# Second-half expert gather: rows collected in a double-buffered SBUF tile and added to x by GpSimd

A Trainium2 kernel in raw Bass, reviewed for correctness before it was run.

## The reference

~~~python
import numpy as np
import jax
import jax.numpy as jnp
def _softmax(x, axis=-1):
    return jax.nn.softmax(x, axis=axis)
def _gelu(x):
    return jax.nn.gelu(x, approximate=True)
def _silu(x):
    return jax.nn.silu(x)
def _sigmoid(x):
    return jax.nn.sigmoid(x)
def _layernorm(x, axis=-1, eps=1e-05):
    m = jnp.mean(x, axis=axis, keepdims=True)
    v = jnp.var(x, axis=axis, keepdims=True)
    return (x - m) / jnp.sqrt(v + eps)
def _scatter_add(tgt, idx, src, axis=0):
    return tgt.at[idx].add(src)
def _segment_sum(src, seg, n):
    return jax.ops.segment_sum(src, seg, n)
kernel_name = 'mk_prb_d1_jaxref_r8_150ec5'
def setup_inputs(seed: int=0):
    np.random.seed(seed)
    _w = jnp.asarray
    def _L0_attn_setup():
        import jax, jax.numpy as jnp
        import numpy as np
        B, S, D, H = (2, 128, 128, 16)
        DK = D // H
        DE = D // 8
        SCALE = 1.0 / float(np.sqrt(DK))
        def _reference_tuple_inner(X, Wq, Wk, Wv, Wo, We):
            b, s, d = X.shape
            h, dk = (H, d // H)
            ctx = X @ We.T
            influence = jnp.einsum('bqe,bke->bqk', ctx, ctx)
            def heads(W):
                return (X @ W.T).reshape(b, s, h, dk).transpose(0, 2, 1, 3)
            Q, K, V = (heads(Wq), heads(Wk), heads(Wv))
            scores = jnp.einsum('bhqd,bhkd->bhqk', Q, K) * SCALE + 0.1 * influence[:, None]
            attn = jax.nn.softmax(scores, axis=-1)
            out = jnp.einsum('bhqk,bhkd->bhqd', attn, V)
            out = out.transpose(0, 2, 1, 3).reshape(b, s, d) @ Wo.T
            return (out, attn)
        key = jax.random.key(seed)
        ks = jax.random.split(key, 6)
        p = lambda k, shape: jax.random.normal(k, shape, dtype=jnp.float32) * 0.02
        return {'X': jax.random.normal(ks[0], (B, S, D), dtype=jnp.float32), 'Wq': p(ks[1], (D, D)), 'Wk': p(ks[2], (D, D)), 'Wv': p(ks[3], (D, D)), 'Wo': p(ks[4], (D, D)), 'We': p(ks[5], (DE, D))}
    _L0_attn_in = _L0_attn_setup()
    def _L0_ffn_setup():
        import jax, jax.numpy as jnp
        import numpy as np
        NUM_EXPERTS = 8
        TOP_K = 2
        key = jax.random.key(seed)
        ks = jax.random.split(key, 6)
        B, S, D, F = (2, 256, 128, 512)
        E = NUM_EXPERTS
        sd = 1.0 / np.sqrt(D)
        sf = 1.0 / np.sqrt(F)
        return {'x': jax.random.normal(ks[0], (B, S, D), dtype=jnp.float32), 'gate_w': jax.random.normal(ks[1], (E, D), dtype=jnp.float32) * sd, 'w1': jax.random.uniform(ks[2], (F, E, D), dtype=jnp.float32, minval=-sd, maxval=sd), 'b1': jax.random.uniform(ks[3], (E, F), dtype=jnp.float32, minval=-sd, maxval=sd), 'w2': jax.random.uniform(ks[4], (D, E, F), dtype=jnp.float32, minval=-sf, maxval=sf), 'b2': jax.random.uniform(ks[5], (E, D), dtype=jnp.float32, minval=-sf, maxval=sf)}
    _L0_ffn_in = _L0_ffn_setup()
    _d = {'L0_attn_X': _L0_attn_in['X'], 'L0_attn_Wq': _L0_attn_in['Wq'], 'L0_attn_Wk': _L0_attn_in['Wk'], 'L0_attn_Wv': _L0_attn_in['Wv'], 'L0_attn_Wo': _L0_attn_in['Wo'], 'L0_attn_We': _L0_attn_in['We'], 'L0_ffn_gate_w': _L0_ffn_in['gate_w'], 'L0_ffn_w1': _L0_ffn_in['w1'], 'L0_ffn_b1': _L0_ffn_in['b1'], 'L0_ffn_w2': _L0_ffn_in['w2'], 'L0_ffn_b2': _L0_ffn_in['b2']}
    _x0 = _d['L0_attn_X']
    _d['L0_attn_X'] = jax.random.normal(jax.random.fold_in(jax.random.key(seed), 1), (32, 256, 128), dtype=_x0.dtype)
    del _x0
    return _d
def reference(L0_attn_X, L0_attn_Wq, L0_attn_Wk, L0_attn_Wv, L0_attn_Wo, L0_attn_We, L0_ffn_gate_w, L0_ffn_w1, L0_ffn_b1, L0_ffn_w2, L0_ffn_b2):
    def _L0_attn_ref(X, Wq, Wk, Wv, Wo, We):
        import jax, jax.numpy as jnp
        import numpy as np
        B, S, D, H = (2, 128, 128, 16)
        DK = D // H
        DE = D // 8
        SCALE = 1.0 / float(np.sqrt(DK))
        def _reference_tuple_inner(X, Wq, Wk, Wv, Wo, We):
            b, s, d = X.shape
            h, dk = (H, d // H)
            ctx = X @ We.T
            influence = jnp.einsum('bqe,bke->bqk', ctx, ctx)
            def heads(W):
                return (X @ W.T).reshape(b, s, h, dk).transpose(0, 2, 1, 3)
            Q, K, V = (heads(Wq), heads(Wk), heads(Wv))
            scores = jnp.einsum('bhqd,bhkd->bhqk', Q, K) * SCALE + 0.1 * influence[:, None]
            attn = jax.nn.softmax(scores, axis=-1)
            out = jnp.einsum('bhqk,bhkd->bhqd', attn, V)
            out = out.transpose(0, 2, 1, 3).reshape(b, s, d) @ Wo.T
            return (out, attn)
        return _reference_tuple_inner(X, Wq, Wk, Wv, Wo, We)[0]
    def _L0_ffn_ref(x, gate_w, w1, b1, w2, b2):
        import jax, jax.numpy as jnp
        import numpy as np
        NUM_EXPERTS = 8
        TOP_K = 2
        logits = jnp.einsum('bsd,ed->bse', x, gate_w)
        probs = jax.nn.softmax(logits, axis=-1)
        topk_probs, topk_idx = jax.lax.top_k(probs, TOP_K)
        oh = jax.nn.one_hot(topk_idx, NUM_EXPERTS, dtype=x.dtype)
        h = jnp.einsum('bsd,fed,bske->bskf', x, w1, oh)
        h = h + jnp.take(b1, topk_idx, axis=0)
        h = jax.nn.gelu(h)
        y = jnp.einsum('bskf,def,bske->bskd', h, w2, oh)
        y = y + jnp.take(b2, topk_idx, axis=0)
        out = jnp.sum(y * topk_probs[..., None], axis=-2)
        return out
    x = L0_attn_X
    xn = _layernorm(x, axis=-1)
    x = x + _L0_attn_ref(xn, L0_attn_Wq, L0_attn_Wk, L0_attn_Wv, L0_attn_Wo, L0_attn_We) + _L0_ffn_ref(xn, L0_ffn_gate_w, L0_ffn_w1, L0_ffn_b1, L0_ffn_w2, L0_ffn_b2)
    return x
_drawn_inputs = setup_inputs
def setup_inputs(seed=0):
    import zlib
    import numpy as np
    out = dict(_drawn_inputs(seed))
    spreads = {}
    factors = {'L0_attn_Wq': 8.0,
     'L0_attn_Wk': 8.0,
     'L0_attn_Wv': 8.0,
     'L0_attn_Wo': 8.0,
     'L0_attn_We': 8.0,
     'L0_ffn_b1': 6.983,
     'L0_ffn_b2': 4.924}
    for name, (base, spread) in spreads.items():
        noise = np.random.default_rng([zlib.crc32(name.encode()), seed]).standard_normal(out[name].shape)
        drawn = base * np.exp(spread * noise) if base else spread * noise
        out[name] = jnp.asarray(drawn.astype(out[name].dtype))
    for name, factor in factors.items():
        out[name] = (out[name] * factor).astype(out[name].dtype)
    return out
~~~

## The kernel before

This version passed the check below.

Parts that the change does not touch are left out, as marked.

~~~python
from contextlib import ExitStack
import concourse.bass as bass
from concourse import mybir
F32 = mybir.dt.float32
F16 = mybir.dt.float16
I32 = mybir.dt.int32
U32 = mybir.dt.uint32
ALU = mybir.AluOpType
ACT = mybir.ActivationFunctionType
AX = mybir.AxisListType
P = 128
D = 128
B = 32
S = 256
H = 16
DK = D // H
DE = D // 8
NE = 8
FF = 512
FC = FF // P
NT = B * S // P
EPS = 1e-5
SLOT = 256
ET = -(-(2 * B * S) // SLOT) + NE
NA = 8
VB = 272
DIGIT = 3
ROWS = 3 * DK + 3 * DE
WCH = 1024
WS = 2.0 ** 8
FS = 2.0 ** 10
SCALE = DK ** -0.5
CTX = (0.1 / SCALE) ** 0.5
RW = 2 * D + 2
LAG = 2
ZROWS = 9
RANGES = ((0, 16), (16, 32), (32, 64))
START = 4
HALF = B // 2
NW = 3 * D + 32
CQ, CK, CV, CE, CG = 0, D, 2 * D, 3 * D, 3 * D + DE
TERMS = ((0, 0), (0, 1), (1, 0))
# ... lines 43 to 48 left out
def attention_flags(k, b0):
    first, last = (0, HALF - 1) if b0 == 0 else (b0, B - 1)
    ahead = {"p": 3, "l": 2, "m": 1}
    return {s: first + (ahead.get(s, 0) if b0 else 0) <= k + off <= last + (0 if b0 else ahead.get(s, 0))
            for s, off in (("p", 3), ("l", 2), ("m", 1), ("x", 0), ("o", -1), ("c", -2))}
ALL = dict.fromkeys("plmxoc", True)
def attention_steps(eng, b0, body):
    for k in range(b0 if b0 else -1, b0 + 2):
        body(Step(k // 2, k % 2), attention_flags(k, b0), k)
    with eng.Fori(b0 // 2 + 1, b0 // 2 + HALF // 2 - 2, 1) as half:
        for r in range(2):
            body(Step(half, r), ALL, None)
    for k in range(b0 + HALF - 4, b0 + HALF + 2):
        body(Step(k // 2, k % 2), attention_flags(k, b0), k)
def expert_steps(body, expert_of=lambda t: None, first=-1, last=ET, e=None):
    for t in range(first, last + 1):
        e, e_before = (expert_of(t) if 0 <= t < ET else None), e
        body(t // 4, t % 4, t + 1 < ET, 0 <= t < ET, t >= 1, e, e_before)
    return e
# ... lines 68 to 76 left out
def build(nc, X, Wsmall, Wo, W12, B1, B2, out):
    with ExitStack() as ctx:
        def sb(name, shape, dt):
            return ctx.enter_context(nc.sbuf_tensor(name, shape, dt))
        def sem(name):
            return ctx.enter_context(nc.semaphore(name))
        slots_x = nc.dram_tensor("slots_x", [ET * SLOT, RW // 2], F32, kind="Internal").ap()
        slots_y = nc.dram_tensor("slots_y", [ET * SLOT, D], F32, kind="Internal").ap()
        qk_dram = nc.dram_tensor("qk_dram", [2, 3 * DK, H * 2 * S], F16, kind="Internal").ap()
        ctx_dram = nc.dram_tensor("ctx_dram", [2, B // 2, 2 * DE, 6 * S], F16, kind="Internal").ap()
# ... lines 87 to 96 left out
        A = sb("A", [P, NA, 2, S], F32)
        V = sb("V", [P, 2, 4 * VB], F32)
        O = sb("O", [P, 2, 2, S], F32)
# ... lines 100 to 118 left out
        prob = sb("prob", [P, NT], F32)
        pos = [sb(f"pos{i}", [P, NT], U32) for i in range(2)]
        picked = sb("picked", [P, NT * NE], F16)
        cnt8 = sb("cnt8", [P, 4, NE], F32)
# ... lines 123 to 132 left out
        def temp(n, dt=F32):
            cols = n * (2 if dt == F32 else 1)
            taken[0] += cols
            v = early[:, taken[0] - cols:taken[0]]
            return v.bitcast(F32) if dt == F32 else v
        xn32 = [temp(4 * D).rearrange("p (j d) -> p j d", d=D) for _ in range(4)]
        ws_stage = temp(NW)
        L, Dl, Ex, Ta, Tb, Tc = (temp(NT * NE).rearrange("p (t e) -> p t e", e=NE) for _ in range(6))
        sel0, sel1, score = (temp(NT * NE, F16).rearrange("p (t e) -> p t e", e=NE) for _ in range(3))
        earlier = temp(NT * NE, F16)[0:NT, :].rearrange("p (t e) -> p t e", e=NE)
        best, second, top = (temp(NT) for _ in range(3))
        sel = (sel0, sel1)
        passed = temp(NE)
        tile_of = temp(2, F16)
        assert taken[0] <= 4 * NE * FF
        free = rows[:, :, :].rearrange("p t d -> p (t d)")
        at = [0]
        def carve(n, dt):
            v = free[:, at[0]:at[0] + n * (2 if dt == F32 else 1)]
            at[0] += n * (2 if dt == F32 else 1)
            return v.bitcast(F32) if dt == F32 else v
        rows_p = rows[:, :, 0:2].bitcast(F32)[:, :, 0]
        xr32 = [carve(RW, F32).rearrange("p (s c) -> p s c", s=2) for _ in range(4)]
        xr = [v.bitcast(F16) for v in xr32]
        xt = [carve(2 * SLOT, F16).rearrange("p (a s) -> p a s", a=2) for _ in range(2)]
        h32 = [carve(FC * SLOT, F32).rearrange("p (f s) -> p f s", f=FC) for _ in range(2)]
        hp = [carve(2 * FC * SLOT, F16).rearrange("p (a f s) -> p a f s", a=2, f=FC) for _ in range(2)]
        ye = [carve(2 * D, F32).rearrange("p (s d) -> p s d", s=2) for _ in range(4)]
        b2 = carve(NE * D, F32)
        assert at[0] <= NT * RW
        MX = [ctx.enter_context(nc.psum_tensor(f"mx{i}", [P, 1024], F32)) for i in range(2)]
        bank = [w[:, 512 * i:512 * i + 512] for w in MX for i in range(2)]
        bank += [ctx.enter_context(nc.psum_tensor(f"bank{i}", [P, 512], F32)) for i in range(4, 8)]
        EX, PV, MISC = bank[4:6], bank[6], bank[7]
        def head_values(par, c, g, i):
            at_ = VB * (2 * c + g % 2) - 16 * (g % 2) + 32 * (4 * (g // 2) + i)
            return V[:, par, at_:at_ + 32]
        s_x = [sem(f"s_x{q}") for q in range(4)]
        s_ws, s_small, s_wst, s_b2 = sem("s_ws"), sem("s_small"), sem("s_wst"), sem("s_b2")
        s_xn, s_xa, s_whi, s_wlo, s_cntr, s_earlier, s_place = (sem(n) for n in ("s_xn", "s_xa", "s_whi", "s_wlo", "s_cntr", "s_earlier", "s_place"))
        s_wsc = sem("s_wsc")
        s_te, s_tile = sem("s_te"), sem("s_tile")
        s_pd, s_prob, s_prob1 = sem("s_pd"), sem("s_prob"), sem("s_prob1")
        s_const, s_zero, s_post = sem("s_const"), sem("s_zero"), sem("s_post")
        s_hiw, s_low = sem("s_hiw"), sem("s_low")
        s_d, s_var, s_sd, s_rstd, s_hi, s_rows, s_tr, s_xt, s_gate = (sem(n) for n in ("s_d", "s_var", "s_sd", "s_rstd", "s_hi", "s_rows", "s_tr", "s_xt", "s_gate"))
        s_sub, s_exp8, s_m, s_cnt, s_routed, s_scat = (sem(n) for n in ("s_sub", "s_exp8", "s_m", "s_cnt", "s_routed", "s_scat"))
        s_qk, s_hq, s_lq, s_cx, s_ch, s_cl, s_v, s_vc = (sem(n) for n in ("s_qk", "s_hq", "s_lq", "s_cx", "s_ch", "s_cl", "s_v", "s_vc"))
        s_wr = [sem(f"s_wr{i}") for i in range(2)]
        s_st = [[sem(f"s_st{i}_{g}") for g in range(2)] for i in range(2)]
        s_mr = [[sem(f"s_mr{i}_{a}") for a in range(2)] for i in range(2)]
        s_mx, s_red, s_mt = (sem(n) for n in ("s_mx", "s_red", "s_mt"))
        s_ex, s_xp, s_pv, s_pe = (sem(n) for n in ("s_ex", "s_xp", "s_pv", "s_pe"))
        s_ot, s_rd, s_on, s_oT, s_oTe, s_wo, s_acc = (sem(n) for n in ("s_ot", "s_rd", "s_on", "s_oT", "s_oTe", "s_wo", "s_acc"))
        s_xr = [sem(f"s_xr{i}") for i in range(4)]
        s_ft, s_fx, s_fu, s_fg, s_fh, s_fl, s_fd, s_fy = (sem(n) for n in ("s_ft", "s_fx", "s_fu", "s_fg", "s_fh", "s_fl", "s_fd", "s_fy"))
        s_sp, s_yp = sem("s_sp"), sem("s_yp")
        s_ys = [sem(f"s_ys{i}") for i in range(4)]
        s_yg = [sem(f"s_yg{i}") for i in range(4)]
        s_cw = [sem(f"s_cw{i}") for i in range(4)]
        s_out = sem("s_out")
        block = ctx.enter_context(nc.Block())
        NCONST, NPOST, NPROB, NRANK = 32, 5, 3, 12
        NG = NT // 4
        NCH = 2 * NE * FF // WCH
        def high_chunk(s, k, first_half):
            if not first_half or s.r == 0 or (k is not None and k not in (1, *range(HALF - 4, HALF))):
                return None
            return s.half
        def low_chunk(s, k, first_half):
            if not first_half or s.r == 1 or (k is not None and k not in range(HALF - 4, HALF)):
                return None
            return s.half - 1
        def clear(eng, n0, n1):
            dst = slots_x.rearrange("(p n r) c -> p n (r c)", p=P, r=ZROWS)[:, n0:n1]
            eng.dma_start(dst, zeros.unsqueeze(1).to_broadcast([P, n1 - n0, ZROWS * RW // 2])).then_inc(s_zero, 16)
        @block.sync
        def _(sp):
            sp.dma_start(ws_stage, Wsmall).then_inc(s_ws, 16)
            for q, sm in enumerate(s_x):
                n = slice(q * NT // 4, (q + 1) * NT // 4)
                sp.dma_start(x[:, n, :], X.rearrange("(t p) d -> p t d", p=P)[:, n, :]).then_inc(sm, 16)
            sp.dma_start(wo[:, :], Wo).then_inc(s_small, 16)
            sp.dma_start(b1[:, :], B1).then_inc(s_small, 16)
# ... lines 217 to 225 left out
            def load(half2, par2, g):
                heads = slice(8 * g, 8 * g + 8)
                c = ctx_dram[par2, half2:half2 + 1, 0:DE] if isinstance(half2, int) else ctx_dram[par2, bass.ds(half2, 1), 0:DE]
                c = c.rearrange("o c (n t) -> (o c n) t", n=3)
                sp.dma_start(stack[3 * DK:ROWS, par2, heads, :, :], c.unsqueeze(1).to_broadcast([3 * DE, 8, 2 * S])).then_inc(s_st[par2][g], 16)
                sp.wait_ge(s_wr[par2], 64 * (half2 + 1))
                sp.dma_start(stack[0:3 * DK, par2, heads, :, :], qk_dram[par2, :, 16 * g * S:16 * (g + 1) * S].rearrange("r (h c) -> r h c", h=8)).then_inc(s_st[par2][g], 16)
            def write(par3, n_hq, n_lq):
                q = qk_dram[par3]
                part = 2 * S * P
                sp.wait_ge(s_hq, n_hq)
                sp.dma_start(bass.AP(q.tensor, q.offset + part, [[2 * S, P], [S, 2], [1, S]]), hi_qk[:, :, :]).then_inc(s_wr[par3], 16)
                sp.dma_start(bass.AP(q.tensor, q.offset, [[2 * S, P], [2 * part + S, 2], [1, S]]), hi_qk[:, :, :]).then_inc(s_wr[par3], 16)
                sp.wait_ge(s_lq, n_lq)
                for side in range(2):
                    sp.dma_start(bass.AP(q.tensor, q.offset + (S if side else 2 * part), [[2 * S, P], [1, S]]), lo_qk[:, side, :]).then_inc(s_wr[par3], 16)
            write(0, 1, 1)
            clear(sp, 8, 10)
# ... lines 244 to 257 left out
            xs = slots_x.rearrange("(n s p) c -> n p s c", s=2, p=P)
            ys = slots_y.rearrange("(n s p) d -> n p s d", s=2, p=P)
            def fetch(n):
                if n >= 4:
                    sp.wait_ge(s_ft, n - 3)
                    sp.wait_ge(s_sp, n - 3)
                sp.dma_start(xr32[n % 4], xs[n]).then_inc(s_xr[n % 4], 16)
            def attend(s, f, k, first_half=True):
# ... lines 266 to 272 left out
                for g in range(2):
# ... lines 274 to 278 left out
                    if f["l"]:
                        if k is None or k >= 0:
                            sp.wait_ge(s_ex, 16 * b + 8 * g + 8)
                        load(half2, par2, g)
                    if f["m"]:
                        shift_rows(g, b1_, par1)
                    if g == 0 and f["p"]:
                        n_hq, n_lq, n_st = (v if isinstance(v, int) else sp.to_reg(v) for v in (b3_ + 1, b3_ + 1, 32 * half3))
                        if k is None or b3_ >= 2:
                            for h in range(2):
                                sp.wait_ge(s_st[par3][h], n_st)
                        write(par3, n_hq, n_lq)
                c = low_chunk(s, k, first_half)
                if c is not None:
                    sp.wait_ge(s_wlo, 2 * c + 2)
                    src = W12[:, (c + 1) * WCH:(c + 2) * WCH] if isinstance(c, int) else W12[:, bass.ds((c + 1) * WCH, WCH)]
                    sp.dma_start(w_stage[:, :], src).then_inc(s_wst, 16)
            attention_steps(sp, 0, attend)
            def expert(quad, r, a, b, c, e, e_before):
                t = 4 * quad + r
                if a and 4 <= t + 3 < ET:
                    fetch(t + 3)
                if c and (not isinstance(t, int) or t >= 2):
                    store(t - 2, (r - 2) % 4)
            def store(n, buf):
                sp.wait_ge(s_yp, n + 1)
                dst = ys[n] if isinstance(n, int) else ys[bass.ds(n, 1)].rearrange("n p s d -> (n p) s d")
                sp.dma_start(dst, ye[buf]).then_inc(s_ys[buf], 16)
            expert_steps(expert)
            store(ET - 1, (ET - 1) % 4)
            out_v = out.rearrange("(n s p) d -> n p s d", s=2, p=P)
            def attend_store(s, f, k):
                attend(s, f, k, False)
                if f["c"]:
                    b = s.at(-2)[0]
                    n_yg, n_acc = (v if isinstance(v, int) else sp.to_reg(v) for v in (32 * (b - HALF + 1), b + 1))
                    for q in range(2):
                        sp.wait_ge(s_yg[2 + q], n_yg)
                    sp.wait_ge(s_acc, n_acc)
                    for n in (b - HALF, b):
                        if isinstance(n, int):
                            sp.dma_start(out_v[n], x[:, 2 * n:2 * n + 2, :]).then_inc(s_out, 16)
                        else:
                            sp.dma_start(out_v[bass.ds(n, 1)].rearrange("n p s d -> (n p) s d"), x[:, bass.ds(2 * n, 2), :]).then_inc(s_out, 16)
            attention_steps(sp, HALF, attend_store)
            sp.wait_ge(s_out, 16 * B)
        @block.gpsimd
        def _(pool):
            c = [0]
            def const(ins, wait=False):
                c[0] += 1
                ins.then_inc(s_const, 1)
                if wait:
                    pool.wait_ge(s_const, c[0])
            const(pool.memset(ident[:, :], 0.0))
            const(pool.memset(ident16[:, :], 0.0))
            const(pool.memset(before[:, :], 1.0))
            const(pool.memset(ones16[:, :], 1.0), wait=True)
            for m in (ident, ident16):
                const(pool.affine_select(out=m[:, :], in_=m[:, :], compare_op=ALU.not_equal, fill=1.0, base=0,
                                         pattern=[[-1, P]], channel_multiplier=1))
            const(pool.affine_select(out=before[:, :], in_=before[:, :], compare_op=ALU.is_gt, fill=0.0, base=0,
                                     pattern=[[1, P]], channel_multiplier=-1))
            const(pool.iota(tile_no[:, :], pattern=[[0, 1]], base=0, channel_multiplier=1))
            const(pool.memset(digits[:, :], 0.0), wait=True)
            const(pool.tensor_copy(tile_t[:, :], tile_no[:, :]))
# ... lines 345 to 369 left out
            def sum_experts(out_, v, into):
                link(pool.tensor_tensor(into[:, :, 0:4], v[:, :, 0:4], v[:, :, 4:8], ALU.add))
                link(pool.tensor_tensor(into[:, :, 0:2], into[:, :, 0:2], into[:, :, 2:4], ALU.add))
                link(pool.tensor_tensor(out_, into[:, :, 0], into[:, :, 1], ALU.add))
            for g in range(NG):
                for i, (t0, t1) in enumerate(RANGES):
# ... lines 376 to 387 left out
            tiles, upto, before_, start_ = (cnt8[:, i, :] for i in range(4))
            link(pool.tensor_scalar(tiles, upto, SLOT / 2 - 0.5, 1 / SLOT, ALU.add, ALU.mult))
            link(pool.tensor_scalar(tiles, tiles, 2.0 ** 23, None, ALU.add))
            link(pool.tensor_scalar(tiles, tiles, -2.0 ** 23, None, ALU.add))
            link(pool.tensor_tensor(lower[:, :, :], lower[:, :, :], tiles.unsqueeze(1).to_broadcast([P, NE, NE]), ALU.mult))
            sum_experts(before_, lower, lower)
            link(pool.tensor_scalar(start_, before_, float(SLOT), None, ALU.mult))
            link(pool.tensor_tensor(upto, before_, tiles, ALU.add))
            assert chain[0] == NRANK
            link(pool.tensor_tensor(Ta, Ta, start_.unsqueeze(1).to_broadcast([P, NT, NE]), ALU.add))
            def places(j, into):
                link(pool.tensor_tensor(into, Ta, sel[j], ALU.mult))
                sum_experts(tmp[2 + j][:, :], into, into)
                pool.tensor_copy(pos[j][:, :], tmp[2 + j][:, :]).then_inc(s_place, 1)
                pool.wait_ge(s_place, j + 1)
            def low_half(c, h):
# ... lines 404 to 410 left out
            for j in range(2):
                for t in range(NT):
# ... lines 413 to 415 left out
                    if j == 1 and t == 0:
                        pool.wait_ge(s_scat, 16 * NT)
                        pool.tensor_copy(rows_p, prob[:, :]).then_inc(s_prob1, 1)
                        pool.wait_ge(s_prob1, 1)
                    pool.indirect_dma_start(slots_x, bass.IndirectOffsetOnAxis(pos[j][:, t:t + 1], 0), rows[:, t, :].bitcast(F32), None).then_inc(s_scat, 16)
                    if n == 3:
                        places(1, Tc)
                    c_lo, h_lo = n_low // 2, n_low % 2
                    if c_lo < NCH - 1 and n_ex >= 16 * (2 * c_lo + 2) + 8 + 3 * h_lo:
                        low_half(c_lo, h_lo)
                        n_low += 1
            assert n_low == 2 * (NCH - 1)
            def weigh(n):
                pool.wait_ge(s_sp, n + 1)
                pool.wait_ge(s_fy, n + 1)
                for h in range(2):
                    ins = pool.tensor_scalar(ye[n % 4][:, h, :], ye[n % 4][:, h, :], slot_p[:, n % 4, h:h + 1], None, ALU.mult)
                ins.then_inc(s_yp, 1)
            for n in range(ET):
                pool.wait_ge(s_xr[n % 4], 16 * (n // 4 + 1))
                if n >= 4:
                    pool.wait_ge(s_yp, n - 3)
                pool.tensor_copy(slot_p[:, n % 4, :], xr32[n % 4][:, :, 0]).then_inc(s_sp, 1)
                if n >= 3:
                    weigh(n - 3)
            for n in range(ET - 3, ET):
                weigh(n)
            for sm in s_ys:
                pool.wait_ge(sm, 16 * (ET // 4))
            for n in range(HALF):
                for m in range(8):
                    j, i = m // 4, m % 4
                    t = 2 * (n + HALF) + i if i < 2 else 2 * n + i - 2
                    pool.wait_ge(s_ex, min(16 * (HALF + n) + 2 * (m + LAG) + 2, 16 * B))
                    if 2 * n + j:
                        pool.wait_ge(s_yg[i], 32 * n + 16 * j)
                    pool.indirect_dma_start(x[:, t, :], None, slots_y, bass.IndirectOffsetOnAxis(pos[j][:, t:t + 1], 0), compute_op=ALU.add).then_inc(s_yg[i], 16)
        @block.scalar
        def _(act):
            act.wait_ge(s_const, 5)
            act.activation(probe[:, :], ones16[0:1, 0:1], ACT.Sqrt)
            act.wait_ge(s_ws, 16)
            act.activation(ws[:, 0, :], ws_stage, ACT.Copy, scale=WS).then_inc(s_hiw, 1)
            act.wait_ge(s_const, NCONST)
            def root(h):
                half = slice(*RANGES[h])
                act.wait_ge(s_var, h + 1)
                act.activation(tmp[1][:, half], tmp[0][:, half], ACT.Sqrt).then_inc(s_sd, 1)
            def project_hi(b):
                act.wait_ge(s_qk, b + 1)
                if b:
                    act.wait_ge(s_wr[1 - b % 2], 64)
                act.activation(hi_qk[:, :, :].rearrange("p a t -> p (a t)"), MISC[:, :], ACT.Copy, scale=1 / WS).then_inc(s_hq, 1)
            def context_hi(r):
                act.wait_ge(s_cx, r + 1)
                act.activation(part_c[r][:, 1, :], bank[5][:, :], ACT.Copy, scale=CTX / WS).then_inc(s_ch, 1)
            def normalise(g):
                for i, (t0, t1) in enumerate(RANGES):
                    if 4 * g == t0:
                        act.wait_ge(s_rstd, i + 1)
                if g >= 4:
                    act.wait_ge(s_rows, g - 3)
                for j in (2, 3):
                    t = 4 * g + j
# ... lines 480 to 506 left out
            def attend(s, f, k, first_half=True):
# ... lines 508 to 512 left out
                for u in range(8):
# ... lines 514 to 521 left out
                    if (u == 1 and f["o"]) or (u == 5 and f["x"]):
                        bb, pp, gg = (bo, paro, 1) if u == 1 else (b, par, 0)
                        act.wait_ge(s_pv, 4 * bb + 2 * gg + 2)
                        if k is None or bb >= 2:
                            act.wait_ge(s_ot, bb - 1)
                        act.activation(O[:, pp, gg, :], PV[:, 0:S], ACT.Copy).then_inc(s_pe, 1)
# ... lines 528 to 538 left out
                    if u == 1 and f["p"]:
                        act.wait_ge(s_qk, b3_ + 1)
                        if k is None or b3_ >= 1:
                            act.wait_ge(s_wr[1 - par3], 64 * (s.at(2)[2] + 1))
                        act.activation(hi_qk[:, :, :].rearrange("p a t -> p (a t)"), MISC[:, :], ACT.Copy, scale=1 / WS).then_inc(s_hq, 1)
# ... lines 544 to 548 left out
                    if u == 3 and f["m"]:
                        act.wait_ge(s_v, b1_ + 1)
                        if k is None or b1_ >= 2:
                            act.wait_ge(s_pv, 4 * b1_ - 4)
                        act.activation(V[:, par1, :].rearrange("p (n j) -> p n j", n=4)[:, :, 0:256].rearrange("p n (j d) -> p n j d", d=32)[:, :, :, 0:DK],
                                       MISC[:, 0:S].rearrange("p (n j d) -> p n j d", n=4, d=DK), ACT.Copy, scale=1 / WS).then_inc(s_vc, 1)
                    if u == 2 and c_lo is not None:
                        act.activation(w_stage[:, :], w_stage[:, :], ACT.Copy, scale=FS).then_inc(s_wsc, 1)
                    if k == 1 and u == 6:
                        act.wait_ge(s_routed, 2)
                        act.wait_ge(s_place, 2)
                    if u == 6 and ch is not None:
                        act.wait_ge(s_wst, 16 * (ch + 1))
                        dst = w12[:, 0, ch * WCH:(ch + 1) * WCH] if isinstance(ch, int) else w12[:, 0, bass.ds(ch * WCH, WCH)]
                        act.activation(dst, w_stage[:, :], ACT.Copy, scale=FS).then_inc(s_whi, 1)
                    if u == 7 and f["o"]:
                        act.wait_ge(s_oT, bo + 1)
                        if k is None or bo >= 1:
                            act.wait_ge(s_wo, bo)
                        act.activation(oT[:, :], MISC[:, 0:2 * P], ACT.Copy).then_inc(s_oTe, 1)
            attention_steps(act, 0, attend)
            def expert(quad, r, a, b, c, e, e_before):
# ... lines 571 to 573 left out
                if b:
                    if not isinstance(t, int) or t >= 2:
                        act.wait_ge(s_fl, 2 * t - 2)
                    for fc in range(FC):
                        if fc == 2 and a:
                            turned_tokens(t + 1)
                        act.wait_ge(s_fu, 4 * t + fc + 1)
                        act.activation(h32[r % 2][:, fc, :], bank[fc][:, 0:SLOT], ACT.Gelu_apprx_tanh, bias=b1[:, bass.ds(e + fc, 1)], scale=1 / FS).then_inc(s_fg, 1)
            expert_steps(expert, experts.of, 0)
            attention_steps(act, HALF, lambda s, f, k: attend(s, f, k, False))
        @block.vector
        def _(dve):
# ... lines 586 to 601 left out
            def spread(h):
# ... lines 603 to 605 left out
                dve.wait_ge(s_d, chain[0])
                for out_, a, b_, op in ((t1, st[:, :, 1], st[:, :, 4], ALU.add), (t2, st[:, :, 1], st[:, :, 4], ALU.subtract), (t3, st[:, :, 2], st[:, :, 5], ALU.add)):
                    ins = dve.tensor_tensor(out_, a, b_, op)
                link(ins)
                dve.tensor_scalar(mean[:, half], t1, 0.5, None, ALU.mult)
                dve.tensor_tensor(t2, t2, t2, ALU.mult)
                link(dve.tensor_scalar(t3, t3, 1.0 / D, EPS, ALU.mult, ALU.add))
                dve.scalar_tensor_tensor(out=t0, in0=t2, scalar=0.25, in1=t3, op0=ALU.mult, op1=ALU.add).then_inc(s_var, 1)
                dve.wait_ge(s_var, h + 1)
            def scale(h):
# ... lines 616 to 620 left out
                link(dve.tensor_tensor(t3, t3, t0, ALU.mult))
                link(dve.tensor_scalar(t3, t3, -0.5, 1.5, ALU.mult, ALU.add))
                link(dve.tensor_tensor(rstd[:, half], t2, t3, ALU.mult))
                dve.scalar_tensor_tensor(out=shift[:, half], in0=mean[:, half], scalar=-1.0, in1=rstd[:, half], op0=ALU.mult, op1=ALU.mult).then_inc(s_rstd, 1)
# ... lines 625 to 642 left out
            def route(h):
# ... lines 644 to 654 left out
                link(dve.tensor_tensor(sel0_, score_, each(best, half), ALU.is_equal))
                link(dve.scalar_tensor_tensor(out=L_, in0=sel0_, scalar=-3.0e38, in1=Dl_, op0=ALU.mult, op1=ALU.add))
                link(dve.tensor_reduce(second[:, half], L_, AX.X, ALU.max))
                dve.tensor_tensor(Tb_, L_, each(second, half), ALU.subtract).then_inc(s_sub, 1)
# ... lines 659 to 661 left out
                link(dve.tensor_tensor(sel1_, score_, each(best, half), ALU.is_equal))
                dve.tensor_tensor(picked[:, :].rearrange("p (t e) -> p t e", e=NE)[:, half, :], sel0_, sel1_, ALU.add).then_inc(s_m, 1)
            measure(0)
            spread(0)
# ... lines 666 to 702 left out
            def tile_experts():
                dve.wait_ge(s_pd, NRANK)
                link(dve.tensor_scalar(passed[:, 0:NE - 1], cnt8[:, 1, 0:NE - 1], tile_t[:, 0:1], None, ALU.is_le))
                link(dve.tensor_reduce(passed[:, NE - 1:NE], passed[:, 0:NE - 1], AX.X, ALU.add))
                dve.tensor_copy(tile_of[:, 0:1], passed[:, NE - 1:NE]).then_inc(s_te, 1)
            def tile_words():
                dve.wait_ge(s_tile, 1)
                for i, unit in enumerate((FF, FC)):
                    dve.tensor_scalar(tile_e[:, i, :], MISC[0:1, 0:ET // 4], float(unit), None, ALU.mult).then_inc(s_routed, 1)
            c_rd = 0
            experts = Experts(nc, dve, tile_e[0:1, 1, :], FC)
            def attend(s, f, k, first_half=True):
                b, par, half = s.at(0)
                b1_, par1, half1 = s.at(1)
                for u in range(8):
                    if first_half and (k, u) in ((HALF, 2), (HALF, 6), (HALF + 1, 2)):
                        experts.load({(HALF, 2): 3, (HALF, 6): 12}.get((k, u), ET // 4))
                    if k == -1 and u == 6:
                        prefix()
                    if k == 0 and u == 0:
                        counted()
                    if k == 0 and u == 2:
                        probs()
                    if k == 0 and u == 4:
                        tile_experts()
                    if k == 0 and u == 7:
                        tile_words()
                    if u == 1 and f["c"]:
                        bc = s.at(-2)[0]
                        if not first_half:
                            for q in range(2):
                                dve.wait_ge(s_yg[q], 32 * (bc - HALF + 1))
                        dve.wait_ge(s_wo, bc + 1)
                        xs_ = x[:, 2 * bc:2 * bc + 2, :] if isinstance(bc, int) else x[:, bass.ds(2 * bc, 2), :]
                        dve.tensor_tensor(xs_, xs_, MISC[:, S:2 * S].rearrange("p (q d) -> p q d", q=2), ALU.add).then_inc(s_acc, 1)
                    if f["m"]:
                        g, qt = u // 2, u % 2
                        a = g // 2
                        dve.wait_ge(s_mx, 8 * b1_ + u + 1)
                        dve.tensor_reduce(mx[:, a, 8 * qt + 4 * (g % 2):8 * qt + 4 * (g % 2) + 4], MX[u % 2][:, :].rearrange("q (h k) -> q h k", h=4), AX.X, ALU.max).then_inc(s_red, 1)
                        if u in (3, 7):
                            dve.wait_ge(s_red, 8 * b1_ + 4 * a + 4)
                            if k is None or b1_ >= 2:
                                dve.wait_ge(s_mr[par1][a], 32 * half1)
                            for i in range(4):
                                ins = dve.transpose(mT[:, par1, a, 32 * i:32 * i + 32], mx[32 * i:32 * i + 32, a, :])
                            ins.then_inc(s_mt, 1)
                    if u == 2 and f["p"]:
                        b3_ = s.at(3)[0]
                        dve.wait_ge(s_hq, b3_ + 1)
                        dve.scalar_tensor_tensor(out=lo_qk[:, :, :].rearrange("p a t -> p (a t)"), in0=MISC[:, :], scalar=1 / WS,
                                                 in1=hi_qk[:, :, :].rearrange("p a t -> p (a t)"), op0=ALU.mult, op1=ALU.subtract).then_inc(s_lq, 1)
                    if u == 5 and f["o"]:
                        bo = s.at(-1)[0]
                        dve.wait_ge(s_ot, bo + 1)
                        v = MISC[:, :].rearrange("q (h r) -> q h r", r=16)
                        dve.reciprocal(rden[:, :], v[:, :, DK]).then_inc(s_rd, 1)
                        dve.wait_ge(s_rd, bo + 1 + c_rd)
                        if k is None or bo >= 1:
                            dve.wait_ge(s_oT, bo)
                        dve.tensor_tensor(o_n[:, :, :, :].rearrange("p q h d -> p (q h) d"), v[:, :, 0:DK], rden[:, :].unsqueeze(2).to_broadcast([P, 2 * H, DK]), ALU.mult).then_inc(s_on, 1)
# ... lines 764 to 768 left out
            def expert(quad, r, a, b, c, e, e_before):
                t = 4 * quad + r
                static = isinstance(t, int)
                if b:
                    par = r % 2
# ... lines 774 to 781 left out
                if c:
# ... lines 783 to 786 left out
                    dve.scalar_tensor_tensor(out=ye[(r - 1) % 4], in0=bank[6 + par][:, 0:2 * D].rearrange("p (s d) -> p s d", s=2), scalar=1 / FS,
                                             in1=b2[:, bass.ds(e_before * (D // FC), D)].unsqueeze(1).to_broadcast([P, 2, D]), op0=ALU.mult, op1=ALU.add).then_inc(s_fy, 1)
            dve.wait_ge(s_post, NPOST)
            attention_steps(dve, 0, attend)
# ... lines 791 to 794 left out
        def _(pe):
            pe.wait_ge(s_const, NCONST)
            pe.wait_ge(s_low, 1)
            def xcols(part, b, n=S, o=0):
                return xT[:, part, b * S + o:b * S + o + n] if isinstance(b, int) else xT[:, part, bass.ds(b * S + o, n)]
            def project(b):
                for side, col in ((0, CQ), (1, CK)):
# ... lines 802 to 813 left out
            for g in range(NG + 2):
# ... lines 815 to 822 left out
                if g >= 2:
                    pe.wait_ge(s_xt, 2 * g - 2)
                    for t in range(4 * g - 8, 4 * g - 4):
                        for n, (pa, pb) in enumerate(((0, 0), (0, 1), (1, 0))):
                            mm = pe.matmul(bank[4 if t < NT // 2 else 6][:, t % (NT // 2) * NE:(t % (NT // 2) + 1) * NE], xT[:, pa, t * P:(t + 1) * P], ws[:, pb, CG:CG + NE], start=(n == 0), stop=(n == 2))
                    mm.then_inc(s_gate, 1)
                if g in (2, 6):
# ... lines 830 to 834 left out
            def drained(u, s, f, k):
                def readers(u, off, f):
                    n = lambda o: s.at(off + o)[0]
                    return {0: f["c"] and (s_acc, n(-2) + 1), 1: f["p"] and (s_lq, n(3) + 1), 3: f["m"] and (s_vc, n(1) + 1),
                            5: f["o"] and (s_on, n(-1) + 1), 7: f["o"] and (s_oTe, n(-1) + 1)}[u]
                off, order = 0, (0, 1, 3, 5, 7)
                at_ = order.index(u) - 1
                while True:
                    if at_ < 0:
                        at_ += 5
                        off -= 1
                        if k is not None:
                            if off < -2:
                                return
                            f = attention_flags(k + off, HALF * phase[0])
                    got = readers(order[at_], off, f)
                    if got:
                        sm, v = got
                        if not isinstance(v, int) or v > 0:
                            pe.wait_ge(sm, v)
                        return
# ... lines 856 to 859 left out
            def attend(s, f, k):
# ... lines 861 to 864 left out
                def values(bb, pp, g):
                    gg, e = g // 2, g % 2
                    pe.wait_ge(s_xp, 16 * bb + 4 * g + 4)
                    if g == 0:
                        pe.wait_ge(s_vc, bb + 1)
                    if e == 0 and (not isinstance(bb, int) or 2 * bb + gg >= 1):
                        pe.wait_ge(s_pe, 2 * bb + gg)
                    for c in range(2):
# ... lines 873 to 1016 left out
def kernel(L0_attn_X, L0_attn_Wq, L0_attn_Wk, L0_attn_Wv, L0_attn_Wo, L0_attn_We, L0_ffn_gate_w, L0_ffn_w1, L0_ffn_b1, L0_ffn_w2, L0_ffn_b2):
# ... lines 1018 to 1035 left out
    ins = [nc.dram_tensor(n, list(a.shape), mybir.dt.from_np(a.dtype), kind="ExternalInput").ap() for n, a in arrays.items()]
    out = nc.dram_tensor("out_rows", [B * S, D], F32, kind="ExternalOutput").ap()
# ... lines 1038 to 1041 left out
~~~

## The change

The combine step used to gather both expert outputs of each token straight into `x` with accumulating indirect DMAs. The new version gathers the first expert's rows into a small double-buffered tile `ye2`, which reuses SBUF left free after the expert phase. It accumulates the second expert's rows there, and one GpSimd `tensor_tensor` per trip adds four token tiles to `x`. A new counter `s_sum` tells the Vector engine that a pair of tiles is ready. The add for trip n-1 is issued in the middle of trip n, so the gathers of one buffer overlap the add from the other.

~~~diff
--- before.py
+++ after.py
@@ -158,8 +158,9 @@
         h32 = [carve(FC * SLOT, F32).rearrange("p (f s) -> p f s", f=FC) for _ in range(2)]
         hp = [carve(2 * FC * SLOT, F16).rearrange("p (a f s) -> p a f s", a=2, f=FC) for _ in range(2)]
         ye = [carve(2 * D, F32).rearrange("p (s d) -> p s d", s=2) for _ in range(4)]
         b2 = carve(NE * D, F32)
+        ye2 = [free[:, 8 * D * i:8 * D * (i + 1)].bitcast(F32).rearrange("p (t d) -> p t d", t=4) for i in range(2)]
         assert at[0] <= NT * RW
         MX = [ctx.enter_context(nc.psum_tensor(f"mx{i}", [P, 1024], F32)) for i in range(2)]
         bank = [w[:, 512 * i:512 * i + 512] for w in MX for i in range(2)]
         bank += [ctx.enter_context(nc.psum_tensor(f"bank{i}", [P, 512], F32)) for i in range(4, 8)]
@@ -185,9 +186,9 @@
         s_ex, s_xp, s_pv, s_pe = (sem(n) for n in ("s_ex", "s_xp", "s_pv", "s_pe"))
         s_ot, s_rd, s_on, s_oT, s_oTe, s_wo, s_acc = (sem(n) for n in ("s_ot", "s_rd", "s_on", "s_oT", "s_oTe", "s_wo", "s_acc"))
         s_xr = [sem(f"s_xr{i}") for i in range(4)]
         s_ft, s_fx, s_fu, s_fg, s_fh, s_fl, s_fd, s_fy = (sem(n) for n in ("s_ft", "s_fx", "s_fu", "s_fg", "s_fh", "s_fl", "s_fd", "s_fy"))
-        s_sp, s_yp = sem("s_sp"), sem("s_yp")
+        s_sp, s_yp, s_sum = sem("s_sp"), sem("s_yp"), sem("s_sum")
         s_ys = [sem(f"s_ys{i}") for i in range(4)]
         s_yg = [sem(f"s_yg{i}") for i in range(4)]
         s_cw = [sem(f"s_cw{i}") for i in range(4)]
         s_out = sem("s_out")
@@ -310,12 +311,9 @@
             def attend_store(s, f, k):
                 attend(s, f, k, False)
                 if f["c"]:
                     b = s.at(-2)[0]
-                    n_yg, n_acc = (v if isinstance(v, int) else sp.to_reg(v) for v in (32 * (b - HALF + 1), b + 1))
-                    for q in range(2):
-                        sp.wait_ge(s_yg[2 + q], n_yg)
-                    sp.wait_ge(s_acc, n_acc)
+                    sp.wait_ge(s_acc, b + 1 if isinstance(b, int) else sp.to_reg(b + 1))
                     for n in (b - HALF, b):
                         if isinstance(n, int):
                             sp.dma_start(out_v[n], x[:, 2 * n:2 * n + 2, :]).then_inc(s_out, 16)
                         else:
@@ -441,16 +439,30 @@
             for n in range(ET - 3, ET):
                 weigh(n)
             for sm in s_ys:
                 pool.wait_ge(sm, 16 * (ET // 4))
+            halves = x[:, :, :].rearrange("p (h t) d -> p h t d", h=2)
+            def add_experts(n):
+                for i in range(4):
+                    pool.wait_ge(s_yg[i], 32 * n + 32)
+                pair = halves[:, :, 2 * n:2 * n + 2, :]
+                pool.tensor_tensor(pair, pair, ye2[n % 2].rearrange("p (h t) d -> p h t d", h=2), ALU.add).then_inc(s_sum, 1)
             for n in range(HALF):
                 for m in range(8):
                     j, i = m // 4, m % 4
-                    t = 2 * (n + HALF) + i if i < 2 else 2 * n + i - 2
+                    t = 2 * n + i if i < 2 else 2 * (n + HALF) + i - 2
                     pool.wait_ge(s_ex, min(16 * (HALF + n) + 2 * (m + LAG) + 2, 16 * B))
-                    if 2 * n + j:
-                        pool.wait_ge(s_yg[i], 32 * n + 16 * j)
-                    pool.indirect_dma_start(x[:, t, :], None, slots_y, bass.IndirectOffsetOnAxis(pos[j][:, t:t + 1], 0), compute_op=ALU.add).then_inc(s_yg[i], 16)
+                    where = bass.IndirectOffsetOnAxis(pos[j][:, t:t + 1], 0)
+                    if j == 0:
+                        if n >= 2:
+                            pool.wait_ge(s_sum, n - 1)
+                        pool.indirect_dma_start(ye2[n % 2][:, i, :], None, slots_y, where).then_inc(s_yg[i], 16)
+                    else:
+                        pool.wait_ge(s_yg[i], 32 * n + 16)
+                        pool.indirect_dma_start(ye2[n % 2][:, i, :], None, slots_y, where, compute_op=ALU.add).then_inc(s_yg[i], 16)
+                    if m == 2 and n:
+                        add_experts(n - 1)
+            add_experts(HALF - 1)
         @block.scalar
         def _(act):
             act.wait_ge(s_const, 5)
             act.activation(probe[:, :], ones16[0:1, 0:1], ACT.Sqrt)
@@ -729,10 +741,9 @@
                         tile_words()
                     if u == 1 and f["c"]:
                         bc = s.at(-2)[0]
                         if not first_half:
-                            for q in range(2):
-                                dve.wait_ge(s_yg[q], 32 * (bc - HALF + 1))
+                            dve.wait_ge(s_sum, bc - HALF + 1)
                         dve.wait_ge(s_wo, bc + 1)
                         xs_ = x[:, 2 * bc:2 * bc + 2, :] if isinstance(bc, int) else x[:, bass.ds(2 * bc, 2), :]
                         dve.tensor_tensor(xs_, xs_, MISC[:, S:2 * S].rearrange("p (q d) -> p q d", q=2), ALU.add).then_inc(s_acc, 1)
                     if f["m"]:
~~~

## The check

The check is the build for the chip, then a run in the instruction-level simulator with its race detector on. The run must end, and the outputs must be finite and agree with the reference within bounds. The ways it can end:

A. it passes
B. a data race: two accesses to the same memory (SBUF, PSUM or DRAM) that nothing orders, a PSUM bank conflict among them
C. a semaphore race: a wait that different increments can meet, or an increment or clear that is not ordered with a wait and can change what the wait sees
D. deadlock or hang: instructions wait on each other for ever, whether the build finds the cycle, the simulator stops, or the run times out
E. NaN or inf turns up in an output or on the way
F. wrong values: finite, but they differ from the reference by more than the check allows
G. a read of memory that was never written or still holds another tile's data, or an access out of bounds
H. the build refuses the kernel: no space, an operand or instruction that the hardware rules do not allow, or a check of the builder such as low-precision accumulation
I. the chip stops the program with an error

## The review, before the run

**`s_yg[i]`, the least trusted place.** Each trip n raises `s_yg[i]` by 32: 16 from the plain gather (j=0) and 16 from the accumulating gather (j=1).

The old code ran `if 2*n + j: pool.wait_ge(s_yg[i], 32 * n + 16 * j)` before every issue. At most one DMA per semaphore was therefore in flight. The new j=0 branch waits only for `s_sum`, and only when `n >= 2`. `s_sum >= n - 1` proves that `add_experts(n - 2)` ended, so it covers `s_yg` up to 32(n-1). It says nothing about trip n-1's j=1 DMA.

With n=1 and i=0:
- After trip 0's j=0 gather, the wait of 16 is met. The j=1 DMA is then issued and would bring the count to 32.
- Trip 1, m=0 issues another gather with `.then_inc(s_yg[0], 16)` and no wait on `s_yg[0]`.
- At m=2, `add_experts(0)` runs `pool.wait_ge(s_yg[i], 32 * n + 32)`, which is 32. Increments worth 48 have been issued by then.

The step from 16 to 32 can come from the old DMA, the new DMA, or a mixture of the two. The Trainium skill's DMA page says the sixteen engines post their increments separately, DMAs on one queue are not ordered in completion, and each in-flight slot needs its own semaphore.

The same holds for i=0, 1 and 2 in every trip n≥1. For i=3, trip n's gather is issued after the add, so that wait covers everything issued. The `s_ex` waits pace issue against PE but order no DMA completion. If the wait passes early, `tensor_tensor` reads `ye2` without its second expert.

The j=1 wait for `32 * n + 16` equals everything issued on that semaphore, so it is sound by itself. The last `add_experts(HALF - 1)` waits for 512, also the total.

**`ye2` storage: safe.** Two buffers of 1024 fp16 columns cover `free[:, 0:2048]`. The four `xr32` buffers take 4·516 = 2064 columns, so only they are overlaid. GpSimd has waited for every `s_xr` and `s_sp`. It has also waited for all `s_ys` at 16·18, which lie behind `s_fy` and thus behind the PE transposes.

**`ye2` reuse: safe.** Trip n overwrites the buffer read by `add_experts(n-2)`, and `s_sum >= n-1` covers that read.

**`x`: safe.** The tile mapping agrees: i=0,1 is tile 2n+i and i=2,3 is 2(n+16)+i-2. `halves[:, :, 2n:2n+2, :]` selects the same four tiles. DVE adds to second-half tiles after `dve.wait_ge(s_sum, bc - HALF + 1)`. SP stores both halves after `s_acc`, which follows that wait, so dropping SP's `s_yg` waits loses nothing. DVE's first-phase adds precede the expert chain that GpSimd has already waited for.

**Deadlock: none found.** DVE's `c` stage for batch b is at step b+2. It needs `add_experts(b-16)`, reached once `s_ex` is 16(b+1)+10, which belongs to step b+1. PE at step b+1 needs only `s_acc` of batch b-1. The largest in-loop threshold for an add is 506, and the final one is clamped to 512, which PE reaches.

**Shapes and build: safe.** The add has at most three free dimensions, is fp32 throughout and stays in SBUF. The indirect gather has the same form as before, with or without `compute_op`. One more semaphore is within the 256 on the core, of which some are reserved.

**Numerics and uninitialised reads: safe.** The j=0 gather writes all of each `ye2` tile before j=1 accumulates. Only the order of the fp32 additions changes.

A detector that assumed in-order completion on GpSimd's queue could let this through. The old j=0 wait had no data reason, since each n touches other tiles of `x`. That suggests it was there to keep one DMA per semaphore in flight.

Chances: A 17%, B 9%, C 67%, D 2%, E 0.5%, F 2%, G 1%, H 1%, I 0.5%.

Forecast: C.

## The result

The version failed with a semaphore race.

~~~text
SemaphoreRace: Pool (I-2258) waits for semaphore $192 s_yg0 >= 32, which can be met by Pool (I-2228) (incremented it to 32) and also by Pool (I-2247) (incremented it to 48): on hardware the wait may pass after either.
~~~

## The repair

A later version passed the same check. Against the failing version:

~~~diff
--- before.py
+++ after.py
@@ -183,19 +183,19 @@
         s_st = [[sem(f"s_st{i}_{g}") for g in range(2)] for i in range(2)]
         s_mr = [[sem(f"s_mr{i}_{a}") for a in range(2)] for i in range(2)]
         s_mx, s_red, s_mt = (sem(n) for n in ("s_mx", "s_red", "s_mt"))
         s_ex, s_xp, s_pv, s_pe = (sem(n) for n in ("s_ex", "s_xp", "s_pv", "s_pe"))
         s_ot, s_rd, s_on, s_oT, s_oTe, s_wo, s_acc = (sem(n) for n in ("s_ot", "s_rd", "s_on", "s_oT", "s_oTe", "s_wo", "s_acc"))
         s_xr = [sem(f"s_xr{i}") for i in range(4)]
         s_ft, s_fx, s_fu, s_fg, s_fh, s_fl, s_fd, s_fy = (sem(n) for n in ("s_ft", "s_fx", "s_fu", "s_fg", "s_fh", "s_fl", "s_fd", "s_fy"))
         s_sp, s_yp, s_sum = sem("s_sp"), sem("s_yp"), sem("s_sum")
         s_ys = [sem(f"s_ys{i}") for i in range(4)]
-        s_yg = [sem(f"s_yg{i}") for i in range(4)]
+        s_yg = [[sem(f"s_yg{r}_{i}") for i in range(4)] for r in range(2)]
         s_cw = [sem(f"s_cw{i}") for i in range(4)]
         s_out = sem("s_out")
         block = ctx.enter_context(nc.Block())
         NCONST, NPOST, NPROB, NRANK = 32, 5, 3, 12
         NG = NT // 4
         NCH = 2 * NE * FF // WCH
         def high_chunk(s, k, first_half):
             if not first_half or s.r == 0 or (k is not None and k not in (1, *range(HALF - 4, HALF))):
                 return None
@@ -437,34 +437,34 @@
                 if n >= 3:
                     weigh(n - 3)
             for n in range(ET - 3, ET):
                 weigh(n)
             for sm in s_ys:
                 pool.wait_ge(sm, 16 * (ET // 4))
             halves = x[:, :, :].rearrange("p (h t) d -> p h t d", h=2)
             def add_experts(n):
                 for i in range(4):
-                    pool.wait_ge(s_yg[i], 32 * n + 32)
+                    pool.wait_ge(s_yg[n % 2][i], 32 * (n // 2) + 32)
                 pair = halves[:, :, 2 * n:2 * n + 2, :]
                 pool.tensor_tensor(pair, pair, ye2[n % 2].rearrange("p (h t) d -> p h t d", h=2), ALU.add).then_inc(s_sum, 1)
             for n in range(HALF):
                 for m in range(8):
                     j, i = m // 4, m % 4
                     t = 2 * n + i if i < 2 else 2 * (n + HALF) + i - 2
                     pool.wait_ge(s_ex, min(16 * (HALF + n) + 2 * (m + LAG) + 2, 16 * B))
                     where = bass.IndirectOffsetOnAxis(pos[j][:, t:t + 1], 0)
                     if j == 0:
                         if n >= 2:
                             pool.wait_ge(s_sum, n - 1)
-                        pool.indirect_dma_start(ye2[n % 2][:, i, :], None, slots_y, where).then_inc(s_yg[i], 16)
+                        pool.indirect_dma_start(ye2[n % 2][:, i, :], None, slots_y, where).then_inc(s_yg[n % 2][i], 16)
                     else:
-                        pool.wait_ge(s_yg[i], 32 * n + 16)
-                        pool.indirect_dma_start(ye2[n % 2][:, i, :], None, slots_y, where, compute_op=ALU.add).then_inc(s_yg[i], 16)
+                        pool.wait_ge(s_yg[n % 2][i], 32 * (n // 2) + 16)
+                        pool.indirect_dma_start(ye2[n % 2][:, i, :], None, slots_y, where, compute_op=ALU.add).then_inc(s_yg[n % 2][i], 16)
                     if m == 2 and n:
                         add_experts(n - 1)
             add_experts(HALF - 1)
         @block.scalar
         def _(act):
             act.wait_ge(s_const, 5)
             act.activation(probe[:, :], ones16[0:1, 0:1], ACT.Sqrt)
             act.wait_ge(s_ws, 16)
             act.activation(ws[:, 0, :], ws_stage, ACT.Copy, scale=WS).then_inc(s_hiw, 1)
~~~

## Why

The fault is the j=0 gather for i=0, 1 and 2 in each trip after trip 0: it is issued before any wait shows that the previous trip's last DMA on the semaphore it raises has landed. The old code ran `pool.wait_ge(s_yg[i], 32 * n + 16 * j)` before every indirect DMA but the very first on each `s_yg[i]`. No two DMAs on one semaphore were then in flight together. The new j=0 branch has only `if n >= 2: pool.wait_ge(s_sum, n - 1)`, and then `pool.indirect_dma_start(ye2[n % 2][:, i, :], None, slots_y, where).then_inc(s_yg[i], 16)`.

The tool's numbers can be counted out for `s_yg[0]`:

- Trip 0, m=0 (j=0): the plain gather raises it to 16.
- Trip 0, m=4 (j=1): after the wait for 16, the accumulating gather raises it to 32. This is I-2228, which "incremented it to 32".
- Trip 1, m=0 (j=0): another plain gather, with no wait on `s_yg[0]` or `s_sum`, raises it to 48. This is I-2247.
- Trip 1, m=2: `add_experts(0)` waits with `pool.wait_ge(s_yg[i], 32 * n + 32)`, that is for 32. This is I-2258. The j=1 waits ask for 32n+16 and never for 32, so no other wait on this semaphore fits.

When that wait is reached, increments worth 48 have been issued. A count of 32 can therefore come from trip 0's second gather or from increments of trip 1's first, as the message says.

For n >= 2 the `s_sum` wait does not help. `s_sum >= n - 1` shows that `add_experts(n - 2)` ended, and that call covered `s_yg[i]` up to 32(n-1). Trip n-1's accumulating gather may still be running.

By the code, i=1 and i=2 have the same fault. For i=2 the gather at m=2 is issued just before `if m == 2 and n: add_experts(n - 1)`. For i=3 the gather comes after that call, which waits for everything issued so far on `s_yg[3]`. The tool names only the first case, so the others rest on counting.

The repair makes the semaphores `s_yg[n % 2][i]`, one set for each `ye2` buffer. Trip n-1 and trip n now count on different semaphores. The same semaphore is next raised in trip n+2, behind `pool.wait_ge(s_sum, n - 1)` taken at n+2, that is `s_sum >= n+1`. That needs `add_experts(n)`, which has waited for every increment so far.

The thresholds follow. Through trip n a parity has seen n//2 + 1 trips of 32, so the add waits for `32 * (n // 2) + 32` and the j=1 gather for `32 * (n // 2) + 16`. Each equals all that has been issued on that semaphore, so the ambiguity is cured and not merely hidden from the check. The wait on `s_sum`, there to protect reuse of `ye2`, now also orders reuse of the semaphore.

The mapping of `t`, the overlay of `ye2`, the Vector engine's `s_sum` wait and SP's dropped `s_yg` waits are unchanged in the passing version and have no part in the failure.

A smaller repair would be to put `pool.wait_ge(s_yg[i], 32 * n)` before the j=0 gather for n >= 1. It should remove the race at the cost of holding that gather until the previous trip's second gather has landed (not run).

The run does not show whether an early pass would have changed any output in the simulator.

## On a chip

It could do harm on a chip. The Trainium skill's DMA page says the DMA engines post their increments separately and that two DMAs in flight on one semaphore can fill each other's count, with stale partitions seen on trn2. Here `add_experts` could then add `ye2` rows that lack the second expert; how often the `s_ex` pacing would let that happen is not shown.

## The review in hindsight

The review chose the right letter and the right place. The deciding step was to ask what the `s_sum` wait proves: "It says nothing about trip n-1's j=1 DMA." It then counted trip 1 with i=0 to "Increments worth 48 have been issued by then" against a wait for 32. Those are the values 32 and 48 in the tool's message.

It also worked out why i=3 is exempt, and it saw that the old j=0 wait had no data reason, because each trip touched other tiles of `x`. That pointed to the wait's real use. The chance left on a pass rested on a detector that might assume in-order completion on one queue; the message shows that this one does not, since both increments come from Pool.

## What to carry to other kernels

When a change drops or moves a wait before a DMA, list every DMA that raises the same semaphore and check that each wait's threshold equals everything issued on it by then, or that each DMA beyond the threshold was issued behind a wait that shows the earlier ones on that semaphore have landed. A wait that protects a double buffer two trips back may say nothing about the DMA of the trip before, so a semaphore shared by both buffers can become ambiguous. Give each in-flight slot its own semaphore, as the Trainium skill's DMA page advises, and count the thresholds per slot, as the passing version does for each tile of each buffer.
